# A change to a kernel

A Trainium2 kernel in raw Bass. Each change is traced through the code before it is run; then its result is given, and at the end why.

## The inputs

From the reference program:

~~~python
kernel_name = 'mk_recurrent_d1_jaxref_r4_b4a310'
~~~

The reference program's inputs, by name, type and shape:

~~~text
L0_attn_x: float32 [8, 512, 512]
L0_attn_Wq: float32 [512, 512]
L0_attn_Wk: float32 [512, 512]
L0_attn_Wv: float32 [512, 512]
L0_attn_Wo: float32 [512, 512]
L0_ffn_w_fc: float32 [2048, 512]
L0_ffn_w_proj: float32 [512, 2048]
~~~

## The kernel

This version passes the check below. Parts that the changes do not touch are left out, as marked.

~~~python
import itertools
from contextlib import ExitStack
import concourse.bass as bass
from concourse import mybir
F32 = mybir.dt.float32
F16 = mybir.dt.float16
BF16 = mybir.dt.bfloat16
ALU = mybir.AluOpType
ACT = mybir.ActivationFunctionType
AX_X = mybir.AxisListType.X
P = 128
NB, S, D = 8, 512, 512
H, DK = 16, 32
NF = DK // 2
F = 4 * D
NT = S // P
ND = D // P
FC = F // P
HS = P // NF
GH = P // DK
NG = H // GH
KS = 3 * DK
SPLITS = 3
KM = KS + SPLITS
# ... lines 25 to 47 left out
OUT_BESIDE_SCORES = (NT - OUT_EARLY) * OUT_MATMULS
BIAS_DVE = 4
LN_STEPS = 9
# ... lines 51 to 57 stand in the diff
DW = D + 2
DOWN_BESIDE_SCORES = (NT - 1) * DOWN_MATMULS
EXP_COLS = [sum(n * ((i + 1) * P + 412) if i else 940 for i, _, n in ROUNDS[:r + 1]) for r in range(NR)]
# ... lines 61 to 73 left out
LAST_BANKS = (0, 1, 2, 3)
# ... lines 75 to 77 left out
def program(nc, x, w_q, w_k, w_v, w_o, w_fc, w_proj, rope_cos, rope_sin, out, norm_row):
    with ExitStack() as ctx:
        def sb(name, shape, dt):
            return ctx.enter_context(nc.sbuf_tensor(name, shape, dt))
        def sem(name):
            return ctx.enter_context(nc.semaphore(name))
        qkT = sb("qkT", [P, 2, 2, ND, 2, 2, P], F16)
        voT = sb("voT", [P, 2, 2, ND, D], F16)
        fcT = sb("fcT", [P, ND, F], F16)
        proj_ones = sb("proj_ones", [P, FC, DW], F16)
        projT = proj_ones[:, :, 1:D + 1]
# ... lines 89 to 92 left out
        arena_f = arena[:].rearrange("p a b c -> p (a b c)")
# ... lines 94 to 115 left out
        split_buf = sb("split_buf", [P, 2, 4, S], F16)
# ... lines 117 to 129 left out
        ident16 = sb("ident16", [P, P], F16)
        ident32 = sb("ident32", [P, P], F32)
# ... lines 132 to 136 left out
        ln = sb("ln", [P, 8, NT], F32)
# ... lines 138 to 141 left out
        w_part = ln[:].rearrange("p k t -> p (k t)")[:, 0:2 * N_ABS]
        w_all = sb("w_all", [P, 6], F32)
        scl = sb("scl", [P, 20], F32)
        raw_attn = [gate_f[:, 0:ND * D].rearrange("p (c d) -> p c d", c=ND), ctxT[:].rearrange("p a b t -> p (a b t)").bitcast(F32).rearrange("p (a t) -> p a t", a=ND),
# ... lines 146 to 153 stand in the diff
        banks = ctx.enter_context(nc.psum_tensor("banks", [P, 8, 512], F32))
        banks_f = banks[:].rearrange("p b c -> p (b c)")
        banks16 = banks[:].rearrange("p b c -> p (b c)").bitcast(F16).rearrange("p (b c) -> p b c", b=8)
        st_region = [banks[:, 0:3, :].rearrange("p b c -> p (b c)"), banks[:, 3:6, :].rearrange("p b c -> p (b c)")]
        w_dma = [sem(f"w_dma{i}") for i in range(6)]
        tab_dma, ones_dma = sem("tab_dma"), sem("ones_dma")
        consts = sem("consts")
# ... lines 161 to 168 stand in the diff
        last_x_dma, last_ready = sem("last_x_dma"), sem("last_ready")
        first_x_dma = [sem(f"first_x_dma{t}") for t in range(NT)]
        resid_dma = [sem("resid_dma0"), sem("resid_dma1")]
        stack_dma = [sem("stack_dma0"), sem("stack_dma1")]
        bn_ready, mv_ready, ln_step = sem("bn_ready"), sem("mv_ready"), sem("ln_step")
        xhat_ready, row_dma, rows_dma = sem("xhat_ready"), sem("row_dma"), sem("rows_dma")
        xT_ps, xhi_ready, xlo_ready = sem("xT_ps"), sem("xhi_ready"), sem("xlo_ready")
        rope_row_ready = sem("rope_row_ready")
        qk_ps, rope_prod_ready, rope_sum_ready = sem("qk_ps"), sem("rope_prod_ready"), sem("rope_sum_ready")
# ... lines 178 to 197 left out
        S_Q, S_K, S_V, S_O, INV, EXP_SCALE, SVO = 0, 1, 2, 3, 4, 8, 9
        G_FC, G_PROJ, INV_G, DIV, INV_DIV, BIT_EPS_G, HALF_GP, MINUS_LIFT = 10, 11, 12, 13, 15, 17, 18, 19
        def col(c):
            return scl[:, c:c + 1]
        units = [("attn", m, o) for m in (2, 0, 1) for o in range(ND)]
        n_first = len(units)
        units += [("fc", o) for o in range(0, FC, 2)]
        units += [("proj", o, f) for o in (0, 2, 1, 3) for f in range(0, 4, 2)]
        n_tern = len(units) - n_first
        units += [("attn", 3, o) for o in range(ND)]
# ... lines 208 to 231 stand in the diff
            if unit[0] == "fc":
                return raw_fc[:, unit[1]:unit[1] + 2, :].rearrange("p o d -> p (o d)")
            return raw_proj[:, unit[1], unit[2] * 512:(unit[2] + 2) * 512]
        block = ctx.enter_context(nc.Block())
        @block.sync
        def _(sp):
            def load_weight(raw, w, n):
                sp.dma_start(raw, w.rearrange("(c p) d -> p c d", p=P)).then_inc(w_dma[n], 16)
# ... lines 240 to 250 stand in the diff
                sp.dma_start(resid[:, t % 2, :], x[b].rearrange("(t p) d -> t p d", p=P)[t]).then_inc(resid_dma[t % 2], 16)
            def store_result(b):
                for t in range(NT):
                    sp.wait_ge(result_ready, b * NT + t + 1)
                    sp.dma_start(out[b].rearrange("(t p) d -> t p d", p=P)[t], result[:, t, :]).then_inc(out_dma, 16)
                    if t + 2 < NT:
                        load_resid(b, t + 2)
            def store_norms(b):
                sp.wait_ge(ln_ready, b + 1)
                for t in range(NT):
                    sp.dma_start(norm_row[t * P:(t + 1) * P], norm_c[:, t:t + 1]).then_inc(row_dma, 16)
            def spread_norms(b, first=False):
                sp.wait_ge(row_dma, b * NT * 16 + NT * 16)
                if not first:
                    sp.wait_ge(invT_ready, b)
                sp.dma_start(norm_rows, norm_row.partition_broadcast(P)).then_inc(rows_dma, 16)
            def body(b, first=False, last=False):
                if not first:
                    load_resid(b - 1, 0)
                    load_resid(b - 1, 1)
                    if b == 1:
                        sp.wait_ge(xT_ps, 2 * NT)
                        load_weight(raw_attn[3], w_o, 3)
                for pair in range(4):
                    stack, heads = (q_stack, k_stack)[pair // 2], slice(HS * (pair % 2), HS * (pair % 2 + 1))
# ... lines 276 to 282 stand in the diff
                    sp.wait_ge(rot_lo_ready, b * 8 + 2 * pair + 2)
                    order = ((0, 0, 1), (0, 1, 0))[pair // 2]
                    for third, part in enumerate(order):
                        for half in range(2):
                            row = third * DK + half * NF
                            sp.dma_start(stack[row:row + NF, heads, :], split_buf[:, pair % 2, 2 * part + half, :]
                                         ).then_inc(stack_dma[pair % 2], 16)
                def load_next():
                    sp.dma_start(x_sb, x[b + 1].rearrange("(t p) d -> p t d", p=P)).then_inc(x_dma, 16)
# ... lines 292 to 295 left out
                sp.wait_ge(maxT_ready, b + 1)
                sp.dma_start(q_stack[KS:KM, :, :], maxT[:, :]).then_inc(max_dma, 16)
                if not last:
# ... lines 299 to 304 stand in the diff
            for b in range(1, NB - 1):
                body(b)
            body(NB - 1, last=True)
            sp.wait_ge(sums_read, 2 * NB)
            sp.dma_start(xhat, x[NB - 1].rearrange("(t p) d -> p t d", p=P)).then_inc(last_x_dma, 16)
            for t in range(NT):
                if t == 0:
                    sp.wait_ge(result_ready, (NB - 1) * NT + 1)
                else:
                    sp.wait_ge(last_ready, t)
                sp.dma_start(out[NB - 1].rearrange("(t p) d -> t p d", p=P)[t], result[:, t, :]).then_inc(out_dma, 16)
            sp.wait_ge(out_dma, NB * NT * 16)
        @block.tensor
        def _(pe):
# ... lines 319 to 335 stand in the diff
                pe.matmul(banks[:, bank, 0:P], w_all[:, m:m + 1].broadcast_to([P, P]), ident32[:], start=True, stop=True).then_inc(w_max_all, 1)
            def add_magnitudes(m):
                pe.wait_ge(w_abs_ready, m + 1)
# ... lines 339 to 345 stand in the diff
            def three_products(out_ap, hi_lo, n, key):
                for c in range(n):
                    for k, (a, r) in enumerate(((0, 0), (0, 1), (1, 0))):
                        lhs, rhs = hi_lo(a, r, c)
                        mm = pe.matmul(out_ap, lhs, rhs, start=(c == 0 and k == 0), stop=(c == n - 1 and k == 2))
                return mm
# ... lines 352 to 358 left out
            def late_out_projection(b):
                for t in range(OUT_EARLY, NT):
                    if t >= 2:
                        pe.wait_ge(scaled_ready, b * NT + t - 1)
                    for c in range(NG):
                        for k, (a, r) in enumerate(((0, 0), (0, 1), (1, 0))):
                            mm = pe.matmul(banks[:, 7 - t % 2, :], ctxT[:, a, c, t * P:(t + 1) * P], voT[:, 1, r, c, :],
                                           start=(c == 0 and k == 0), stop=(c == NG - 1 and k == 2))
                            if c == NG - 1 and k == 2:
                                mm.then_inc(wo_ps, 1)
                            yield
            def turn_tokens(b, t, first=False):
                if t == 0 and not first:
# ... lines 372 to 378 stand in the diff
            def last_out_products(b, t, groups):
                for c in groups:
                    for k, (a, r) in enumerate(((0, 0), (0, 1), (1, 0))):
                        mm = pe.matmul(banks[:, LAST_BANKS[t], :], ctxT[:, a, c, t * P:(t + 1) * P], voT[:, 1, r, c, :],
                                       start=(c == 0 and k == 0), stop=(c == NG - 1 and k == 2))
                return mm
# ... lines 385 to 389 left out
                for t in range(NT):
                    last_out_products(b, t, range(NG - 1, NG)).then_inc(wo_ps, 1)
            def body(b, first=False, last=False):
# ... lines 393 to 415 stand in the diff
                                       ND, "qk").then_inc(qk_ps, 1)
                        for u in TURNS_AFTER_QK[2 * pair + half] if first else []:
                            turn_weights(u, u + 1)
                        if first and (pair, half) == (1, 0):
                            add_magnitudes(0)
# ... lines 421 to 427 stand in the diff
                    i, h0, n = ROUNDS[r]
                    if S_BANKS[r % NSB] in UP_BANKS and r < NSB:
                        pe.wait_ge(sq_ready, b * FC + UP_END[S_BANKS[r % NSB]])
                    if r == 0:
                        for s in stack_dma:
                            pe.wait_ge(s, (b + 1) * 192)
                        pe.wait_ge(rope_prod_ready, b * 16 + 16)
# ... lines 435 to 448 left out
                    pe.matmul(diagonal, ident16[:], mask, start=False, stop=True).then_inc(s_ps, 1)
                for f in range(FC):
                    if f < 2:
                        pe.wait_ge(v_ready, b * NT + 4 - f)
                    elif f < NUB:
                        pe.wait_ge(rope_prod_ready, b * 16 + 12)
# ... lines 455 to 461 stand in the diff
                                           start=(c == 0 and part == 0), stop=(c == ND - 1 and part == 1))
                    mm.then_inc(fc_ps, 1)
                    for u in TURNS_IN_UP.get(f, []) if first else []:
                        turn_weights(u, u + 1)
                    if first and f == 0:
                        add_magnitudes(1)
                    if FC - EARLY <= f < FC - 1:
                        score_round(f - (FC - EARLY))
                def down():
                    for h in range(N_HALF):
# ... lines 472 to 475 left out
                        if h == 0:
                            pe.wait_ge(sq_ready, b * FC + FC - 2)
# ... lines 478 to 485 left out
                        for f in range(FC):
                            if h == 0:
                                pe.wait_ge(hid_lo_ready, b * FC + f + 1)
                            for part in range(2):
                                mm = pe.matmul(banks[:, DOWN_BANKS[h % 3], 0:cols.stop - cols.start],
                                               hid[:, part, f, t * P:(t + 1) * P], proj_ones[:, f, cols],
                                               start=(f == 0 and part == 0), stop=(f == FC - 1 and part == 1))
                            if f == FC - 1:
                                mm.then_inc(down_ps, 1)
                            yield
                    pe.wait_ge(down_kept, b * 4 + 4)
                    for part in range(2):
                        for f in range(FC):
                            mm = pe.matmul(banks[:, 7, :], hid[:, part, f, S - P:S], projT[:, f, :],
# ... lines 500 to 520 left out
                for i in range(NT):
                    mm = pe.transpose(banks16[0:SPLITS * H, 1, i * P:(i + 1) * P],
# ... lines 523 to 529 left out
                for t in range(NT):
                    mm = pe.matmul(banks[:, 6, D // 2 + 2 + t:D // 2 + 3 + t], sq_sum[:, t * P:(t + 1) * P], ones32[:], start=True, stop=True)
# ... lines 532 to 537 left out
                def scores(h):
# ... lines 539 to 547 left out
                    for j in (0, 1, 3, 2):
                        at, n = KEY_COLS[j], S - j * P
                        mm = pe.matmul(ps[:, at:at + n], k_stack[0:KM, h, j * P:(j + 1) * P], q_stack[0:KM, h, j * P:S],
                                       start=True, stop=True)
                    mm.then_inc(st_ps, 1)
                def turn_inverses():
                    pe.wait_ge(inv_split, b + 1)
                    pe.wait_ge(centred, b * NT + 1)
                    for i in range(NT):
                        mm = pe.transpose(banks16[0:SPLITS * H, 6, i * P:(i + 1) * P],
                                          inv_parts[:, i].rearrange("p s h -> p (s h)"), ident16[:])
                    mm.then_inc(invT_ps, 1)
                def weigh(g, j):
# ... lines 561 to 575 left out
                    for k in range(GH):
                        head = GH * g + k
                        mm = pe.matmul(banks[k * DK:(k + 1) * DK, 6, j * P:S], v_sb[:, j, head * DK:(head + 1) * DK],
                                       probs[:, g % 2, k, at:at + n], start=(j == 0), stop=(j == NT - 1),
                                       tile_position=(0, k * DK))
                    if j == NT - 1:
                        mm.then_inc(pv_ps, 1)
                for g in range(NG + 1):
                    for k in range(GH):
# ... lines 585 to 597 left out
                        if g == NG and not last:
                            if k == 0:
                                for t in range(3):
                                    turn_tokens(b + 1, t)
                            if k == 1:
# ... lines 603 to 616 stand in the diff
            body(NB - 1, last=True)
            last_out_projection(NB - 1)
        @block.scalar
        def _(act):
            def keep_weights(u):
                unit = units[u]
                act.wait_ge(w_turned, u + 1)
                if unit[0] != "attn":
# ... lines 625 to 650 stand in the diff
                                     accum_out=w_part[:, N_ABS * m + k:N_ABS * m + k + 1]).then_inc(w_abs_part, 1)
# ... lines 652 to 681 stand in the diff
                        if half == 0 and pair >= 2:
                            act.wait_ge(stack_dma[pair % 2], b * 192 + 96)
                        if half == 0 and pair == 0 and not first:
                            act.wait_ge(ctx_lo, b * NG)
                        nc.scalar.copy(split_buf[:, pair % 2, half, :], rope_sum[:, pair % 2, half, :]).then_inc(rot_hi_ready, 1)
                for pair in range(3):
                    for k in PROJ_SUMS_BEFORE_ROPE[pair] if first else []:
                        sum_magnitudes(1, k)
                    for n, u in enumerate(KEPT_BEFORE_ROPE[pair] if first else []):
                        keep_weights(u)
                        if pair == 2 and n == 1:
                            for k in range(5, N_ABS):
                                sum_magnitudes(1, k)
                    for u in OUT_KEPT_BEFORE_ROPE[pair] if b == 1 else []:
                        keep_weights(u)
                    split_rotated(pair)
                nc.scalar.preload_act_table(ACT.Gelu)
# ... lines 699 to 705 stand in the diff
                    nc.scalar.activation(dst, banks[:, UP_BANKS[f % NUB], :], ACT.Square, scale=col(INV_G)).then_inc(sq_ready, 1)
                for f in range(FC):
                    act.wait_ge(fc_ps, b * FC + f + 1)
                    up = banks[:, UP_BANKS[f % NUB], :]
                    nc.scalar.activation(up, up, ACT.Gelu, scale=col(G_FC)).then_inc(gelu_ready, 1)
                    for u in KEPT_IN_UP.get(f, []) if first else []:
                        keep_weights(u)
# ... lines 713 to 718 left out
                if first:
                    act.wait_ge(rowsum_ps, 1)
                    nc.scalar.copy(w_rowsum[:], banks[:, 6, :]).then_inc(rowsum_kept, 1)
                for r, (i, h0, n) in enumerate(ROUNDS):
                    keys = (i + 1) * P
                    if r in SHORT:
                        act.wait_ge(shifted, b * len(SHORT) + SHORT.index(r) + 1)
                        block = banks[:, S_BANKS[r % NSB], 0:n * keys]
                        nc.scalar.activation(block, block, ACT.Exp, scale=col(EXP_SCALE)).then_inc(short_exp, 1)
                    else:
# ... lines 729 to 732 left out
                        for k in range(n):
                            block = banks[:, S_BANKS[r % NSB], k * keys:(k + 1) * keys]
                            mm = nc.scalar.activation(block, block, ACT.Exp, scale=col(EXP_SCALE),
                                                      bias=exp_bias[:, i, h0 + k:h0 + k + 1],
                                                      accum_out=row_sum[:, i, h0 + k:h0 + k + 1])
                        mm.then_inc(sum_ready, 1)
                    kept_down = FIRST_KEEP_DOWN if first else KEEP_DOWN
                    for h in range(4):
                        if r == kept_down[h]:
                            act.wait_ge(down_ps, b * (N_HALF + 1) + h + 1)
                            first_col, n = h % 2 * (D // 2 + 1), D // 2 + 1 - h % 2
                            nc.scalar.copy(gate_sum[:, h // 2, first_col:first_col + n], banks[:, DOWN_BANKS[h % 3], 0:n]).then_inc(down_kept, 1)
                def split_context(g):
                    act.wait_ge(ctx_ready, b * NG + g + 1)
                    nc.scalar.copy(ctxT[:, 0, g, :], ctx_f32[:, g % 2, :]).then_inc(ctx_hi, 1)
                for h in range(H):
# ... lines 749 to 754 left out
                    nc.scalar.activation(probs[:, g % 2, h % GH, :], st_region[h % 2][:, 0:PROBS], ACT.Exp,
                                         scale=col(EXP_SCALE)).then_inc(probs_ready, 1)
# ... lines 757 to 761 left out
                for t in range(NT):
                    act.wait_ge(centred, b * NT + NT)
                    nc.scalar.activation(tanh_sb[:, t, :], gate[:, t, :], ACT.Tanh,
                                         scale=gate_scale[:, 0, t:t + 1]).then_inc(tanh_ready, 1)
                split_context(3)
            body(0, first=True)
            for b in range(1, NB - 1):
                body(b)
            body(NB - 1, last=True)
# ... lines 771 to 790 stand in the diff
                    dve.wait_ge(w_abs_dve, N_ABS - ABS_ACT)
                nc.vector.tensor_reduce(w_all[:, 4 + m:5 + m], w_part[:, N_ABS * m:N_ABS * (m + 1)], AX_X, ALU.add).then_inc(w_abs_ready, 1)
            def ffn_scales(m):
# ... lines 794 to 800 left out
                if m == 0:
                    step(3, nc.vector.reciprocal(col(INV_G), gamma))
                    step(4, nc.vector.scalar_tensor_tensor(col(BIT_EPS_G), col(INV_G), BIT_EPS, col(INV_G), ALU.mult, ALU.mult))
                else:
                    step(3, nc.vector.tensor_scalar(col(HALF_GP), gamma, 0.5, None, ALU.mult))
                nc.vector.reciprocal(col(INV_DIV + m), col(DIV + m)).then_inc(divisors, 1)
# ... lines 807 to 813 stand in the diff
            def scale_of(k, m, bank, floor):
                at = 3 * k + (k == 3)
                dve.wait_ge(w_max_all, k + 1)
                attn_step(at + 1, nc.vector.tensor_reduce(col(m), banks[:, bank, 0:P], AX_X, ALU.max))
                attn_step(at + 2, nc.vector.tensor_scalar(col(m), col(m), floor, None, ALU.max))
                attn_step(at + 3, nc.vector.reciprocal(col(INV + m), col(m)))
            def out_weights():
                largest(3)
                scale_of(3, 3, 6, 1e-30)
# ... lines 823 to 830 stand in the diff
                                        AX_X, ALU.add, apply_absolute_value=True).then_inc(w_abs_dve, 1)
            def first_weights():
# ... lines 833 to 865 stand in the diff
                    dve.wait_ge(first_x_dma[t], 16)
                elif t == 0:
                    dve.wait_ge(x_dma, b * 16)
# ... lines 869 to 877 left out
            def split_parts(parts, value, factor, ready, count, done):
# ... lines 879 to 884 left out
                nc.vector.tensor_tensor(parts[:, :, 2, :], part_rest[:], parts[:, :, 1, :], ALU.subtract).then_inc(done, 1)
            def scale_by_gate(b, sums, tiles, final=False):
# ... lines 887 to 889 left out
                for t in tiles:
                    dve.wait_ge(wo_ps, b * NT + t + 1)
                    nc.vector.scalar_tensor_tensor(result[:, t, :], banks[:, LAST_BANKS[t] if final else 7 - t % 2, :],
                                                   gate_scale[:, 1, t:t + 1], gate[:, t, :], ALU.mult, ALU.mult).then_inc(scaled_ready, 1)
                    if final and t:
# ... lines 895 to 903 stand in the diff
                for t in tiles:
                    dve.wait_ge(xhi_ready, b * NT + t + 1)
                    tile = xT[:, :, :, t * P:(t + 1) * P]
                    nc.vector.tensor_tensor(tile[:, 1], banks[:, X_BANKS[t], :].rearrange("p (c n) -> p c n", c=ND), tile[:, 0],
                                            ALU.subtract).then_inc(xlo_ready, 1)
            def rope_rows(b):
                dve.wait_ge(rows_dma, b * 16 + 16)
                for k in (1, 0):
                    nc.vector.tensor_tensor(rope_row[:, k, :], norm_rows, rope_tab[:, k, :], ALU.mult).then_inc(rope_row_ready, 1)
            def body(b, first=False, last=False):
# ... lines 914 to 916 left out
                for pair in range(4):
# ... lines 918 to 922 left out
                    for k, (half, table) in enumerate(((0, 0), (1, 1), (0, 1), (1, 0))):
                        nc.vector.tensor_tensor(rope_prods[:, k, :], banks[:, 2 + 2 * (pair % 2) + half, :], rope_row[:, table, :],
                                                ALU.mult).then_inc(rope_prod_ready, 1)
                    if pair >= 2:
                        dve.wait_ge(rot_lo_ready, b * 8 + 2 * (pair - 2) + 2)
                    dve.wait_ge(rope_prod_ready, b * 16 + 4 * pair + 4)
                    for half, op in enumerate((ALU.subtract, ALU.add)):
                        nc.vector.tensor_tensor(rope_sum[:, pair % 2, half, :], rope_prods[:, 2 * half, :], rope_prods[:, 2 * half + 1, :],
# ... lines 931 to 933 left out
                    if pair == 3 and first:
                        total_magnitudes(1)
# ... lines 936 to 941 stand in the diff
                    i, h0, n = ROUNDS[r]
                    return banks[:, S_BANKS[r % NSB], 0:n * (i + 1) * P].rearrange("p (h k) -> p h k", h=n)
                def maxima(r):
# ... lines 945 to 947 left out
                    if 1 <= r <= BIAS_DVE:
                        bi, bh, bn_ = ROUNDS[r - 1]
                        dve.wait_ge(max_ready, b * NR + r)
                        nc.vector.tensor_scalar(exp_bias[:, bi, bh:bh + bn_], row_max[:, bi, bh:bh + bn_], col(EXP_SCALE), -1.0,
                                                ALU.mult, ALU.mult).then_inc(exp_bias_dve, 1)
                    if r in SHORT:
                        dve.wait_ge(max_ready, b * NR + r + 1)
                        nc.vector.tensor_tensor(scores_of(r), scores_of(r),
                                                row_max[:, i, h0:h0 + n].unsqueeze(2).broadcast_to([P, n, P]),
                                                ALU.subtract).then_inc(shifted, 1)
                    if r - SUM_LAG in SHORT:
                        i, h0, n = ROUNDS[r - SUM_LAG]
                        dve.wait_ge(short_exp, b * len(SHORT) + SHORT.index(r - SUM_LAG) + 1)
# ... lines 961 to 967 stand in the diff
                    dve.wait_ge(hid_hi_ready, b * FC + f + 1)
                    nc.vector.scalar_tensor_tensor(hid[:, 1, f, :], up, col(INV_G), hid[:, 0, f, :],
                                                   ALU.mult, ALU.subtract).then_inc(hid_lo_ready, 1)
                    for u in MADE_AFTER_UP.get(f, []) if first else []:
                        round_weights(u)
                    if f >= FC - EARLY:
# ... lines 974 to 985 left out
                nc.vector.tensor_copy(maxT[:, :], banks16[0:SPLITS * H, 1, 0:S]).then_inc(maxT_ready, 1)
# ... lines 987 to 992 left out
                nc.vector.tensor_scalar(sums[:, 0:2], gate_sum[:, 0:2, 0], 1.0 / F, None, ALU.mult).then_inc(sums_read, 1)
                nc.vector.tensor_scalar(sums[:, 2:2 * NT], banks[:, 6, D // 2:D // 2 + 2 * NT - 2], 1.0 / F, None, ALU.mult).then_inc(sums_read, 1)
# ... lines 995 to 1058 left out
        def _(pool):
# ... lines 1060 to 1107 left out
            def normalise(b, first=False):
                for _ in normalise_steps(b, first):
                    pass
# ... lines 1111 to 1199 left out
~~~

## The check

Each version is built for the chip and then run in the instruction-level simulator with its race detector on. The run must end, and the outputs must be finite and agree with the reference within bounds. A version can fail by a data race, a semaphore race, a deadlock, NaN or inf, wrong values, a read of memory that it has not written, or a refusal by the build. The simulator fills memory that was never written with NaN and refuses most reads of bytes that still belong to an earlier tile.

## Change 1, to the kernel above

~~~diff
--- before.py
+++ after.py
@@ -51,7 +51,7 @@
 LN_EARLY = 6
 IN_BANK_1 = LONG.index(max(r for r in range(NR) if S_BANKS[r % NSB] == 1)) + 1
 N_ABS = 8
-ABS_ACT = 3
+ABS_ACT = 6
 DOWN_MATMULS = 2 * FC
 DOWN_BANKS = (7, 5, 6)
 N_HALF = 2 * (NT - 1)
@@ -146,8 +146,6 @@
                     v_sb[:], xhat]
         raw_fc = stacks[:].rearrange("p a h t -> p (a h t)").bitcast(F32).rearrange("p (c d) -> p c d", c=FC)
         raw_proj = arena_f[:, 0:8192].rearrange("p (c d) -> p c d", c=ND)
-        rings = [split_buf[:].rearrange("p a (b s) t -> p (a b) s t", s=2),
-                 arena_f[:, 0:2048].bitcast(F16).rearrange("p (b s t) -> p b s t", b=4, s=2)]
         rounded = [gate_f[:, 0:NT * D].rearrange("p (s c) -> p s c", s=2),
                    ctxT[:].rearrange("p a b t -> p (a b t)").bitcast(F32).rearrange("p (s c) -> p s c", s=2)]
         magnitudes = resid[:].rearrange("p a t -> p (a t)")
@@ -161,8 +159,10 @@
         w_max_ready, w_max_all = sem("w_max_ready"), sem("w_max_all")
         w_abs_part, w_abs_dve, w_abs_ready, w_abs_all = sem("w_abs_part"), sem("w_abs_dve"), sem("w_abs_ready"), sem("w_abs_all")
         attn_scl_step, ffn_scl_step = sem("attn_scl_step"), sem("ffn_scl_step")
-        w_hi_ready, w_unit_ready = sem("w_hi_ready"), sem("w_unit_ready")
-        w_turned, w_kept = sem("w_turned"), sem("w_kept")
+        fc_dma = [sem("fc_dma0"), sem("fc_dma1")]
+        attn_hi, attn_kept = sem("attn_hi"), sem("attn_kept")
+        w_unit_ready, w_turned, tern_kept = sem("w_unit_ready"), sem("w_turned"), sem("tern_kept")
+        first_xhat = sem("first_xhat")
         divisors = sem("divisors")
         rowsum_ps, rowsum_kept = sem("rowsum_ps"), sem("rowsum_kept")
         x_dma, out_dma, max_dma = sem("x_dma"), sem("out_dma"), sem("max_dma")
@@ -208,24 +208,31 @@
         n_units = len(units)
         fu = [n_first + k for k in range(n_tern)]
         ou = [n_first + n_tern + k for k in range(ND)]
-        TURNS_AFTER_V = [[4], [5], [6], [7]]
-        TURNS_AFTER_QK = [[8, 9], [10, 11], [], [], fu[0:2], fu[2:3], fu[3:4], fu[4:5]]
+        TURNS_AFTER_V = [[4], [5], [6], [7, 8]]
+        FC_SUMS_AFTER_V = [(), (0,), (1,), (2,)]
+        TURNS_AFTER_QK = [[9, 10], [11], [], [], fu[0:2], fu[2:3], fu[3:4], fu[4:5]]
         TURNS_IN_UP = {0: fu[5:7], 1: fu[7:8], 2: fu[8:10], 3: fu[10:11], 4: fu[11:12], 6: fu[12:13], 7: fu[13:14], 8: fu[14:15], 9: fu[15:16]}
         MADE_AFTER_ROPE = [fu[0:2], fu[2:5], fu[5:8], fu[8:12]]
         MADE_AFTER_UP = {3: fu[12:13], 4: fu[13:14], 5: fu[14:15], 6: fu[15:16]}
-        PROJ_SUMS_BEFORE_ROPE = [(), (0, 1, 2), (3, 4), ()]
+        PROJ_SUMS_BEFORE_ROPE = [(), (0, 1), (2, 3, 4), ()]
         KEPT_BEFORE_ROPE = [[], fu[0:2], fu[2:5], []]
         KEPT_IN_UP = {0: fu[5:7], 1: fu[7:8], 2: fu[8:10], 3: fu[10:11], 4: fu[11:12], 6: fu[12:13], 7: fu[13:14], 8: fu[14:15], 9: fu[15:16]}
         OUT_TURNS_AFTER_QK = [[], ou[0:1], ou[1:2], ou[2:3], ou[3:4], [], [], []]
         OUT_KEPT_BEFORE_ROPE = [ou[0:1], ou[1:3], ou[3:4], []]
         def turn_bank(u):
-            if u < 3:
-                return (6, 7, 5)[u]
+            if u < ND:
+                return (6, 7, 5, 4)[u]
             if n_first <= u < n_first + n_tern:
                 return 6 if u % 2 == n_first % 2 else 0 if u < n_first + 4 else 3
-            return 6 + (u + 1) % 2
-        def ring(u):
-            return rings[u >= n_first][:, u % 4]
+            return 6 + u % 2
+        def attn_order(u):
+            return u if u < n_first else u - n_tern
+        def kept_parts(u, part):
+            _, m, o = units[u]
+            src = banks[:, turn_bank(u), :].rearrange("p (c n) -> p c n", c=ND)
+            if m >= 2:
+                return [(voT[:, m - 2, part, :, o * P:(o + 1) * P], src)]
+            return [(qkT[:, m, part, :, o // 2, o % 2, :], src)]
         def rounded_unit(u):
             return rounded[u // 2 % 2][:, u % 2, :]
         def raw_part(unit):
@@ -240,11 +247,16 @@
             for t in range(NT):
                 sp.dma_start(x_sb[:, t, :], x[0].rearrange("(t p) d -> t p d", p=P)[t]).then_inc(first_x_dma[t], 16)
             load_weight(raw_attn[2], w_v, 2)
-            load_weight(raw_attn[0], w_q, 0)
-            load_weight(raw_attn[1], w_k, 1)
+            for m, w in enumerate((w_q, w_k)):
+                rows = w.rearrange("(pair h f two) d -> pair two f h d", pair=2, h=HS, f=NF)
+                for o in range(ND):
+                    sp.dma_start(raw_attn[m][:, o, :], rows[o // 2, o % 2]).then_inc(w_dma[m], 16)
             sp.dma_start(rope_tab[:, 0, :], rope_cos).then_inc(tab_dma, 16)
             sp.dma_start(rope_tab[:, 1, :], rope_sin).then_inc(tab_dma, 16)
-            load_weight(raw_fc, w_fc, 4)
+            def load_fc(half):
+                chunks = slice(half * FC // 2, (half + 1) * FC // 2)
+                sp.dma_start(raw_fc[:, chunks, :], w_fc.rearrange("(c p) d -> p c d", p=P)[:, chunks, :]).then_inc(fc_dma[half], 16)
+            load_fc(0)
             def load_resid(b, t):
                 if t >= 2:
                     sp.wait_ge(result_ready, b * NT + t - 1)
@@ -276,7 +288,7 @@
                     if pair == 0 and not first:
                         sp.wait_ge(st_ps, b * H)
                     if pair % 2 == 0 and first:
-                        sp.wait_ge(w_unit_ready, n_first + FC // 4 * (1 + pair // 2))
+                        sp.wait_ge(w_unit_ready, FC // 4 * (1 + pair // 2))
                     if pair == 2 and first:
                         for row in range(KS, KM):
                             sp.dma_start(k_stack[row:row + 1, :, :], ones16[0:H * S // P, :]).then_inc(ones_dma, 16)
@@ -299,6 +311,7 @@
                     store_norms(b + 1)
                     spread_norms(b + 1)
             store_norms(0)
+            load_fc(1)
             spread_norms(0, first=True)
             load_weight(raw_proj, w_proj, 5)
             body(0, first=True)
@@ -319,17 +332,28 @@
             pe.wait_ge(consts, 1)
             def turn_weights(first, end):
                 for u in range(first, end):
-                    pe.wait_ge(w_unit_ready, u + 1)
-                    if u >= 3:
-                        pe.wait_ge(w_kept, u - 2 if u < 5 else u if u == n_first else u - 1)
-                    if u == n_first + 5:
-                        pe.wait_ge(rope_prod_ready, 16)
-                    for k in range(8 if n_first <= u < n_first + n_tern else 0):
-                        mm = pe.transpose(banks[:, turn_bank(u) + k // 4, (k % 4) * P:(k % 4 + 1) * P],
-                                          rounded_unit(u)[:, k * P:(k + 1) * P], ident32[:])
-                    for k in range(8 if u < n_first or u >= n_first + n_tern else 0):
-                        mm = pe.transpose(banks16[:, turn_bank(u), k * P:(k + 1) * P],
-                                          ring(u)[:, k // 4, (k % 4) * P:(k % 4 + 1) * P], ident16[:])
+                    if n_first <= u < n_first + n_tern:
+                        n = u - n_first
+                        pe.wait_ge(w_unit_ready, n + 1)
+                        if n < 2:
+                            pe.wait_ge(attn_kept, n_first)
+                        else:
+                            pe.wait_ge(tern_kept, n - 1)
+                        if n == 5:
+                            pe.wait_ge(rope_prod_ready, 16)
+                        for k in range(8):
+                            mm = pe.transpose(banks[:, turn_bank(u) + k // 4, (k % 4) * P:(k % 4 + 1) * P],
+                                              rounded_unit(u)[:, k * P:(k + 1) * P], ident32[:])
+                    else:
+                        _, m, o = units[u]
+                        if o == 0:
+                            pe.wait_ge(w_dma[m], 64 if m < 2 else 16)
+                        if n_first + n_tern <= u < n_first + n_tern + 2:
+                            pe.wait_ge(tern_kept, n_tern)
+                        elif u >= ND:
+                            pe.wait_ge(attn_kept, attn_order(u) - 1 if u > ND + 1 else u - ND + 1)
+                        for c in range(ND):
+                            mm = pe.transpose(banks[:, turn_bank(u), c * P:(c + 1) * P], raw_attn[m][:, o, c * P:(c + 1) * P], ident32[:])
                     mm.then_inc(w_turned, 1)
             def spread_largest(k, m, bank):
                 pe.wait_ge(w_max_ready, k + 1)
@@ -339,7 +363,7 @@
                 pe.matmul(banks[:, 5 * m, 0:1], ones32[:].broadcast_to([P, P]), w_all[:, 4 + m:5 + m], start=True, stop=True
                           ).then_inc(w_abs_all, 1)
             def ternary_row_sums():
-                pe.wait_ge(w_kept, n_first + n_tern)
+                pe.wait_ge(tern_kept, n_tern)
                 for f in range(FC):
                     mm = pe.matmul(banks[:, 6, :], ones16[:], projT[:, f, :], start=(f == 0), stop=(f == FC - 1))
                 mm.then_inc(rowsum_ps, 1)
@@ -372,7 +396,12 @@
                     pe.wait_ge(probs_ready, b * H - 1)
                 if t == 3 and not first:
                     pe.wait_ge(probs_ready, b * H)
-                pe.wait_ge(xhat_ready, b * NT + t + 1)
+                if t == 3 and first:
+                    pe.wait_ge(attn_scl_step, 1)
+                if first and t >= 2:
+                    pe.wait_ge(first_xhat, t - 1)
+                else:
+                    pe.wait_ge(xhat_ready, b * NT + t + 1 if first else b * NT + t - 1)
                 for c in range(ND):
                     mm = pe.transpose(banks[:, X_BANKS[t], c * P:(c + 1) * P], xhat[:, t, c * P:(c + 1) * P], ident32[:])
                 mm.then_inc(xT_ps, 1)
@@ -393,23 +422,27 @@
                 for t in range(NT):
                     pe.wait_ge(xlo_ready, b * NT + t + 1)
                     if t == 0 and first:
-                        pe.wait_ge(w_kept, ND)
+                        pe.wait_ge(attn_kept, ND)
                     if t >= 2:
                         pe.wait_ge(v_ready, b * NT + t - 1)
                     three_products(banks[:, t % 2, :],
                                    lambda a, r, c: (xT[:, a, c, t * P:(t + 1) * P], voT[:, 0, r, c, :]),
                                    ND, "v").then_inc(v_ps, 1)
+                    if first and t == 0:
+                        spread_largest(1, 0, 4)
+                    if first and t == 3:
+                        spread_largest(2, 1, 5)
                     for u in TURNS_AFTER_V[t] if first else []:
                         turn_weights(u, u + 1)
-                    if first and t == 2:
-                        spread_largest(2, 1, 5)
                 if b == 1:
                     spread_largest(3, 3, 6)
                 for pair in range(4):
                     if pair >= 2:
                         pe.wait_ge(rope_prod_ready, b * 16 + 4 * (pair - 2) + 4)
                     if first:
-                        pe.wait_ge(w_kept, ND + 2 * pair + 2)
+                        pe.wait_ge(attn_kept, ND + 2 * pair + 2)
+                    if first and pair == 1:
+                        pe.wait_ge(attn_scl_step, 7)
                     for half in range(2):
                         three_products(banks[:, 2 + 2 * (pair % 2) + half, :],
                                        lambda a, r, c: (qkT[:, pair // 2, r, c, pair % 2, half, :], xT[:, a, c, :]),
@@ -421,7 +454,7 @@
                         for u in OUT_TURNS_AFTER_QK[2 * pair + half] if b == 1 else []:
                             turn_weights(u, u + 1)
                 if b == 1:
-                    pe.wait_ge(w_kept, n_units)
+                    pe.wait_ge(attn_kept, n_units - n_tern)
                 if not first:
                     out_projection(b - 1)
                 def score_round(r):
@@ -455,7 +488,7 @@
                     else:
                         pe.wait_ge(sq_ready, b * FC + f - NUB + 1)
                     if first:
-                        pe.wait_ge(w_kept, n_first + max(f // 2 + 1, 4))
+                        pe.wait_ge(tern_kept, max(f // 2 + 1, 4))
                     for c in range(ND):
                         for part in range(2):
                             mm = pe.matmul(banks[:, UP_BANKS[f % NUB], :], fcT[:, c, f * P:(f + 1) * P], xT[:, part, c, :],
@@ -603,14 +636,10 @@
                                 turn_tokens(b + 1, 3)
                     if g > 0:
                         weigh(g - 1, NT - 1)
-            spread_largest(0, 2, 1)
-            turn_weights(0, 2)
-            for t in range(2):
+            turn_weights(0, ND)
+            spread_largest(0, 2, 3)
+            for t in range(NT):
                 turn_tokens(0, t, first=True)
-            for t in range(2, NT):
-                turn_weights(t, t + 1)
-                turn_tokens(0, t, first=True)
-            spread_largest(1, 0, 4)
             body(0, first=True)
             for b in range(1, NB - 1):
                 body(b)
@@ -625,26 +654,25 @@
                     lifted = banks[:, turn_bank(u):turn_bank(u) + 2, :].rearrange("p b c -> p (b c)")
                 if unit[0] == "fc":
                     dst = fcT[:, :, unit[1] * P:(unit[1] + 2) * P].rearrange("p c (o n) -> p o c n", o=2)
-                    mm = nc.scalar.activation(dst, lifted.rearrange("p (o c n) -> p o c n", o=2, c=ND), ACT.Sign, bias=col(MINUS_LIFT))
+                    nc.scalar.activation(dst, lifted.rearrange("p (o c n) -> p o c n", o=2, c=ND), ACT.Sign, bias=col(MINUS_LIFT)
+                                         ).then_inc(tern_kept, 1)
                 elif unit[0] == "proj":
                     _, o, f = unit
-                    mm = nc.scalar.activation(projT[:, 4 * f:4 * f + 8, o * P:(o + 1) * P], lifted.rearrange("p (f n) -> p f n", f=8),
-                                              ACT.Sign, bias=col(MINUS_LIFT))
+                    nc.scalar.activation(projT[:, 4 * f:4 * f + 8, o * P:(o + 1) * P], lifted.rearrange("p (f n) -> p f n", f=8),
+                                         ACT.Sign, bias=col(MINUS_LIFT)).then_inc(tern_kept, 1)
                 else:
                     _, m, o = unit
-                    src = banks16[:, turn_bank(u), :].rearrange("p (s c n) -> p s c n", s=2, c=ND)
-                    if m >= 2:
-                        mm = nc.scalar.copy(voT[:, m - 2, :, :, o * P:(o + 1) * P], src)
-                    for part, half in [(p, h) for p in range(2) for h in range(2)] if m < 2 else []:
-                        part_src = src[:, part].rearrange("p c (h f two) -> p c f h two", h=GH, two=2)[:, :, :, :, half]
-                        dst = qkT[:, m, part, :, o // 2, half, :].rearrange("p c (f h) -> p c f h", h=HS)
-                        mm = nc.scalar.copy(dst[:, :, :, GH * (o % 2):GH * (o % 2) + GH], part_src)
-                mm.then_inc(w_kept, 1)
+                    act.wait_ge(attn_scl_step, {2: 3, 0: 6, 1: 9, 3: 13}[m])
+                    for dst, src in kept_parts(u, 0):
+                        mm = nc.scalar.activation(dst, src, ACT.Copy, scale=col(INV + m))
+                    mm.then_inc(attn_hi, 1)
             def sum_magnitudes(m, k):
                 raw = (raw_fc, raw_proj)[m].rearrange("p c d -> p (c d)")
                 width = F * D // P // N_ABS
-                if k == 0:
-                    act.wait_ge(w_dma[4 + m], 16)
+                if m == 0 and k % 4 == 0:
+                    act.wait_ge(fc_dma[k // 4], 16)
+                if m == 1 and k == 0:
+                    act.wait_ge(w_dma[5], 16)
                 if m or k:
                     act.wait_ge(w_abs_part, ABS_ACT * m + k)
                 nc.scalar.activation(magnitudes, raw[:, k * width:(k + 1) * width], ACT.Abs,
@@ -652,30 +680,31 @@
             def normalise(b, t):
                 act.wait_ge(ln_ready, b + 1)
                 nc.scalar.activation(xhat[:, t, :], x_sb[:, t, :], ACT.Identity, scale=ln[:, 6, t:t + 1],
-                                     bias=ln[:, 7, t:t + 1]).then_inc(xhat_ready, 1)
+                                     bias=ln[:, 7, t:t + 1]).then_inc(first_xhat, 1)
             def split_tokens(b, tiles=range(NT)):
                 for t in tiles:
                     act.wait_ge(xT_ps, b * NT + t + 1)
                     nc.scalar.copy(xT[:, 0, :, t * P:(t + 1) * P],
                                    banks[:, X_BANKS[t], :].rearrange("p (c n) -> p c n", c=ND)).then_inc(xhi_ready, 1)
-            for t in range(NT):
+            for t in range(2, NT):
                 normalise(0, t)
-            for u in range(2):
+            for u in range(ND):
                 keep_weights(u)
-            split_tokens(0, (0,))
-            for u in range(2, ND):
-                keep_weights(u)
-            split_tokens(0, range(1, NT))
+            split_tokens(0)
             def body(b, first=False, last=False):
                 for t in range(NT):
                     act.wait_ge(v_ps, b * NT + t + 1)
                     nc.scalar.activation(v_sb[:, t, :], banks[:, t % 2, :], ACT.Copy, scale=norm_c[:, t:t + 1]).then_inc(v_ready, 1)
                     for u in TURNS_AFTER_V[t] if first else []:
                         keep_weights(u)
-                for u in range(2 * ND, 3 * ND) if first else []:
+                    for k in FC_SUMS_AFTER_V[t] if first else ():
+                        sum_magnitudes(0, k)
+                for u in range(9, n_first) if first else []:
                     keep_weights(u)
-                    if u < 2 * ND + ABS_ACT:
-                        sum_magnitudes(0, u - 2 * ND)
+                    if u >= 10:
+                        sum_magnitudes(0, u - 7)
+                if first:
+                    sum_magnitudes(0, 5)
                 def split_rotated(pair):
                     for half in range(2):
                         act.wait_ge(rope_sum_ready, b * 8 + 2 * pair + half + 1)
@@ -699,7 +728,7 @@
                 def square(f):
                     act.wait_ge(hid_lo_ready, b * FC + f + 1)
                     if b == 1 and f == 0:
-                        act.wait_ge(w_unit_ready, n_units)
+                        act.wait_ge(w_turned, n_units)
                     if f > NSQ:
                         act.wait_ge(sq_added, b * (FC - 1) + f - NSQ)
                     dst = sq_sum[:] if f == 0 else squares[f % NSQ]
@@ -771,20 +800,18 @@
         @block.vector
         def _(dve):
             def largest(m):
-                dve.wait_ge(w_dma[m], 16)
+                dve.wait_ge(w_dma[m], 64 if m < 2 else 16)
                 nc.vector.tensor_reduce(w_all[:, m:m + 1], raw_attn[m].rearrange("p c d -> p (c d)"), AX_X, ALU.max,
                                         apply_absolute_value=True).then_inc(w_max_ready, 1)
             def attn_step(k, ins):
                 ins.then_inc(attn_scl_step, 1)
                 dve.wait_ge(attn_scl_step, k)
-            def split_weights(u):
+            def keep_low(u):
                 _, m, o = units[u]
-                if 4 <= u:
-                    dve.wait_ge(w_turned, u - 3)
-                nc.vector.tensor_scalar(ring(u)[:, 0, :], raw_attn[m][:, o, :], col(INV + m), None, ALU.mult).then_inc(w_hi_ready, 1)
-                dve.wait_ge(w_hi_ready, u + 1 if u < n_first else u + 1 - n_tern)
-                nc.vector.scalar_tensor_tensor(ring(u)[:, 1, :], raw_attn[m][:, o, :], col(INV + m), ring(u)[:, 0, :],
-                                               ALU.mult, ALU.subtract).then_inc(w_unit_ready, 1)
+                dve.wait_ge(attn_hi, attn_order(u) + 1)
+                for (dst, src), (high, _) in zip(kept_parts(u, 1), kept_parts(u, 0)):
+                    mm = nc.vector.scalar_tensor_tensor(dst, src, col(INV + m), high, ALU.mult, ALU.subtract)
+                mm.then_inc(attn_kept, 1)
             def total_magnitudes(m):
                 dve.wait_ge(w_abs_part, ABS_ACT + N_ABS * m)
                 if m == 0:
@@ -807,7 +834,9 @@
                 dve.wait_ge(divisors, m + 1)
             def round_weights(u):
                 k, m = u - n_first, int(units[u][0] == "proj")
-                if k >= 4:
+                if k < 4:
+                    dve.wait_ge(w_turned, n_first)
+                else:
                     dve.wait_ge(w_turned, u - 3)
                 nc.vector.tensor_scalar(rounded_unit(u), raw_part(units[u]), col(INV_DIV + m), LIFT,
                                         ALU.mult, ALU.add).then_inc(w_unit_ready, 1)
@@ -823,8 +852,6 @@
                 attn_step(14, nc.vector.tensor_tensor(col(SVO), col(S_V), col(S_O), ALU.mult))
                 nc.vector.tensor_scalar(gate_scale[:, 1, :], gate_scale[:, 0, :], col(SVO), None, ALU.mult).then_inc(ffn_step, 1)
                 dve.wait_ge(ffn_step, 7)
-                for u in ou:
-                    split_weights(u)
             def absolute_sum(k):
                 width = F * D // P // N_ABS
                 nc.vector.tensor_reduce(w_part[:, k:k + 1], raw_fc.rearrange("p c d -> p (c d)")[:, k * width:(k + 1) * width],
@@ -833,33 +860,32 @@
                 nc.vector.memset(col(MINUS_LIFT), -LIFT)
                 statistics(0)
                 largest(2)
-                scale_of(0, 2, 1, 1e-30)
+                normalise(0, range(2))
+                scale_of(0, 2, 3, 1e-30)
                 for u in range(ND):
-                    split_weights(u)
+                    keep_low(u)
+                split_tokens(0, (0, 1))
                 largest(0)
-                split_tokens(0, (0,))
+                split_tokens(0, (2,))
                 scale_of(1, 0, 4, 1e-12)
-                split_weights(ND)
-                split_tokens(0, (1, 2))
-                split_weights(ND + 1)
                 split_tokens(0, (3,))
-                for u in range(ND + 2, 2 * ND):
-                    split_weights(u)
+                keep_low(ND)
                 largest(1)
+                keep_low(ND + 1)
+                keep_low(ND + 2)
                 scale_of(2, 1, 5, 1e-12)
-                for u in range(2 * ND, 3 * ND - 2):
-                    split_weights(u)
-                dve.wait_ge(w_dma[4], 16)
-                for k in range(ABS_ACT, N_ABS - 2):
-                    absolute_sum(k)
-                for u in range(3 * ND - 2, 3 * ND):
-                    split_weights(u)
+                keep_low(ND + 3)
+                keep_low(ND + 4)
+                dve.wait_ge(tab_dma, 32)
+                rope_rows(0)
+                dve.wait_ge(fc_dma[1], 16)
+                keep_low(ND + 5)
+                absolute_sum(N_ABS - 2)
+                keep_low(ND + 6)
+                absolute_sum(N_ABS - 1)
+                keep_low(ND + 7)
                 attn_step(10, nc.vector.scalar_tensor_tensor(col(EXP_SCALE), col(S_Q), DK ** -0.5 / ROPE_SHRINK ** 2, col(S_K),
                                                              ALU.mult, ALU.mult))
-                dve.wait_ge(tab_dma, 32)
-                rope_rows(0)
-                for k in range(N_ABS - 2, N_ABS):
-                    absolute_sum(k)
                 total_magnitudes(0)
             def token_statistics(b, t):
                 if b == 0:
@@ -895,9 +921,9 @@
                         dve.wait_ge(last_x_dma, 16)
                         dve.wait_ge(scaled_ready, b * NT + t + 1)
                         nc.vector.tensor_tensor(result[:, t, :], result[:, t, :], xhat[:, t, :], ALU.add).then_inc(last_ready, 1)
-            def normalise(b):
+            def normalise(b, tiles=range(NT)):
                 dve.wait_ge(ln_ready, b + 1)
-                for t in range(NT):
+                for t in tiles:
                     nc.vector.tensor_scalar(xhat[:, t, :], x_sb[:, t, :], ln[:, 6, t:t + 1], ln[:, 7, t:t + 1],
                                             ALU.mult, ALU.add).then_inc(xhat_ready, 1)
             def split_tokens(b, tiles=range(NT)):
@@ -936,6 +962,8 @@
                         ffn_scales(1)
                     for u in MADE_AFTER_ROPE[pair] if first else []:
                         round_weights(u)
+                    for u in OUT_KEPT_BEFORE_ROPE[pair] if b == 1 else []:
+                        keep_low(u)
                 if not first:
                     scale_by_gate(b - 1, b * 8 + 8, range(OUT_EARLY))
                 def scores_of(r):
@@ -961,7 +989,7 @@
                         nc.vector.tensor_reduce(row_sum[:, i, h0:h0 + n], scores_of(r - SUM_LAG), AX_X, ALU.add).then_inc(short_summed, 1)
                 for f in range(FC):
                     if f % (FC // 2) == 0 and first:
-                        dve.wait_ge(w_unit_ready, n_first + n_tern - (0 if f else n_tern // 4))
+                        dve.wait_ge(w_unit_ready, n_tern - (0 if f else n_tern // 4))
                     dve.wait_ge(gelu_ready, b * FC + f + 1)
                     up = banks[:, UP_BANKS[f % NUB], :]
                     nc.vector.tensor_scalar(hid[:, 0, f, :], up, col(INV_G), None, ALU.mult).then_inc(hid_hi_ready, 1)
~~~

### Trace

1. Hunks in order.
 - `ABS_ACT` goes from 3 to 6.
 - `rings` are removed.
 - New semaphores are `fc_dma`, `attn_hi`, `attn_kept`, `tern_kept` and `first_xhat`.
 - Turn and sum schedules are edited; `turn_bank` becomes (6,7,5,4), then `6 + u % 2`; `kept_parts` is added.
 - w_q and w_k load through four permuted DMAs each; w_fc loads in two halves; the sync wait on `w_unit_ready` is renumbered.
 - `turn_weights` transposes raw fp32 attention weights, with new waits.
 - Ternary row sums wait on `tern_kept`; `turn_tokens` gets a new xhat count.
 - The PE body moves `spread_largest` and adds `attn_scl_step` waits.
 - The PE start is reordered.
 - ACT scales and keeps the high parts; DVE keeps the low parts from PSUM. ACT normalises tiles 2 and 3, DVE tiles 0 and 1.
 - DVE `first_weights` is reordered, `split_weights` is gone, and `keep_low` is called in b == 1.

2. Constants. `n_first` = 12, `n_tern` = 8 + 8 = 16, `n_units` = 32, `ou` = 28..31. `attn_order(28)` = 12.

3. Do the magnitude sums still add up? ACT does k = 0,1,2 after V, then 3 and 4 at u = 10 and 11, then 5: six increments. DVE does 6 and 7, matching `N_ABS - ABS_ACT` = 2. For m = 1, ACT does 0,1, then 2,3,4, then 5..7: the total is 14 = 6 + 8. Each `w_part` column is written once. k = 0 waits on half 0 and k = 4 on half 1, and each sum covers two chunks of raw_fc. The sums close.

4. Permuted loads. `rows[o // 2, o % 2]` is [16, 8, 512], 128 rows into [128, 512], the same kind of reshape as the stack DMAs in reverse. Four DMAs of 16 give 64, and `largest` and `turn_weights` wait for 64. Partition f*8+h matches the old destination `(f h)`. The load is complete before use.

5. xhat counts. DVE gives 2 in batch 0. Batch 1 then adds four, so tile t needs 2 + t + 1 = t + 3 = 4 + t - 1. The formula `b * NT + t - 1` gives exactly that. Tiles 2 and 3 of batch 0 use `first_xhat` 1 and 2. These agree.

6. `attn_scl_step` numbers. `scale_of(0)` takes 1..3, `scale_of(1)` 4..6, `scale_of(2)` 7..9, EXP_SCALE 10, `scale_of(3)` 11..13. ACT waits {2:3, 0:6, 1:9, 3:13}, the reciprocal's step each time. ACT Copy with a column scale is already used for `v_sb`.

7. Banks for u < 12. Units 0..3 use 6,7,5,4. u = 4 waits `attn_kept` 1 (unit 0, bank 6), u = 5 waits 2 (unit 1, bank 7), u = 6 waits 5 (unit 4), and u = 11 waits 10 (unit 9). `attn_kept` is incremented by DVE after its low-part read, and that read waits on `attn_hi`. ACT and DVE therefore never share a bank unordered here.

8. Spread results in batch 0. Bank 3 is written by `spread_largest(0, 2, 3)`, and token tile 3 waits `attn_scl_step` 1, the DVE reduce of it. Bank 4 is written by `spread_largest(1, 0, 4)` after `attn_kept` 4; bank 5 by the third. Pair 1 of QK writes 4 and 5 after `attn_scl_step` 7, the reduce of bank 5. Each spread result is read before it is overwritten.

9. Deadlock in the start? PE V at t = 0 needs `attn_kept` 4 and xlo 1, which DVE gives before `largest(0)`. `scale_of(1)` waits for PE after V 0. `keep_low(4)` needs ACT after `v_ready` 1. `largest(1)` comes before `keep_low(5)`, and PE at t = 3 spreads before turning 7 and 8; turn 8 needs `attn_kept` 7, and `keep_low(6)` comes before `scale_of(2)`. No cycle appears.

10. Ternary units. n = 0 and 1 wait `attn_kept` 12; n = 2 waits `tern_kept` 1, the reader of n = 0 in the same banks. `round_weights` for k < 4 waits `w_turned` 12, after which gate_f and ctxT hold no raw weight PE still needs.

11. Output weights in b == 1. PE runs `spread_largest(3, 3, 6)`: it waits `w_max_ready` 4, then writes `banks[:, 6, 0:P]` and increments `w_max_all`. DVE `scale_of(3, 3, 6, 1e-30)` waits for `w_max_all` 4 and reads `banks[:, 6, 0:P]`, giving `attn_scl_step` 11. Does anything hold PE off bank 6 until then? `OUT_TURNS_AFTER_QK[1]` is `ou[0:1]`, so u = 28 is turned after pair 0, half 1, and `turn_bank(28)` = 6 + 28 % 2 = 6.

12. Waits of PE between the two. Pair 0 has no `rope_prod_ready` wait (only `pair >= 2`). The `attn_kept` and `attn_scl_step` 7 waits are under `first`. `three_products` has none. In `turn_weights(28)`, `w_dma[3]` ≥ 16 was already met before `largest(3)`, and `tern_kept` ≥ 16 was met in batch 0. The old code waited `w_unit_ready, u + 1`, raised by `split_weights`, which ran behind `scale_of(3)` on DVE; that wait is gone, and unit 28 formerly sat in bank 7.

13. Could an earlier wait imply the reduce? V's `xlo_ready` and `v_ready` waits precede the spread matmul, and the DVE reduce needs the spread's `w_max_all`, so they cannot cover it. The first transpose of u = 28 writes columns 0:128 of bank 6, exactly what DVE reads. The pair 0 products in between, 24 matmuls of 512 columns, make it late in time but do not order it. The Trainium skill's PSUM page says that two engines on one bank and quadrant need a semaphore guard and the hardware does not arbitrate.

14. Keeping unit 28: ACT waits step 13 and `w_turned`, so its read is sound. `square` waits for `w_turned` 32. The data read by the reduce is the only unguarded item; in likely timing the values stay right, so the fault is the missing order.

15. Weighing. The counts, scale steps and batch 0 banks hold. The printed lines leave a write-after-read on bank 6 between the DVE reduce of `scale_of(3)` and the PE transpose of unit 28 with no semaphore path, on every schedule. No NaN, refusal or cycle was found ahead of it. The forecast is a race report on PSUM bank 6 in batch 1.

Verdict before the run: it fails with a data race (chance of passing: 12 in 100).

### Result

The version failed with a data race.

~~~text
PsumBankConflict: PSUM bank conflict (core 0): PE WRITE(banks) and the earlier DVE READ(banks) both use PSUM bank 6, partitions 0-31, and nothing orders them: the earlier instruction is DVE instruction #239 and engine PE is only synchronized with DVE instructions through #238.
Prior Instruction I-11379 : DVE TensorReduce wait:S[w_max_all]>=4 out=[dt.float32@scl_set+3:[[20, 128], [1, 1]]] in=[dt.float32@banks_set+3072:[[4096, 128], [1, 128]]] op=AluOpType.max axis=AxisListType.X  update:S[attn_scl_step]++1
Current Instruction I-1808 :  PE Matmult wait:S[tern_kept]>=16 out=[dt.float32@banks_set+3072:[[4096, 128], [1, 128]]] in=[dt.float32@ident32_set:[[128, 128], [1, 128]], dt.float32@xh_buf_set:[[2048, 128], [1, 128]]] start_tensor_calc=True stop_tensor_calc=True is_transpose=True tile_size=(128, 128) tile_position=(0, 0) 
~~~

## Trying a fix

Steps 11 to 13 found it: the message's DVE TensorReduce #239, with update S[attn_scl_step], is the first reduce of `scale_of(3, 3, 6, 1e-30)`; PE's unit 28 transpose knows DVE only through #238. That reduce raises `attn_scl_step` to 11, so `turn_weights` must wait for 11.

~~~diff
--- before.py
+++ after.py
@@ -351,4 +351,5 @@
                         if n_first + n_tern <= u < n_first + n_tern + 2:
                             pe.wait_ge(tern_kept, n_tern)
+                            pe.wait_ge(attn_scl_step, 11)
                         elif u >= ND:
                             pe.wait_ge(attn_kept, attn_order(u) - 1 if u > ND + 1 else u - ND + 1)
~~~

The wait puts the unit 28 transpose after the DVE reduce of bank 6. No cycle should follow: the reduce needs `w_max_all` 4, which PE raises before pair 0, and the old `w_unit_ready` wait lay behind the same scale. Steps 12 and 13 only follow 11, so the count is safe. The remaining risk is a later hazard in batch 1, likely around the reuse of `xhat` in left-out code. Chance of passing: 85 in 100.

The patched version passed the check.

The run confirms that the wait for `attn_scl_step` 11 closes the reported pair; the patched version was not run on a chip. The patch cures the fault: the transpose now follows the completed reduce of bank 6. For unit 29 the same wait adds nothing, since PE has already met it for unit 28. The missing order between that reduce and PE's first output turn, which the patch supplies, is the fault itself. The forecast's left-out `xhat` reuse, marked likely, brought no report.

## Why change 1 failed

The deciding rule is from the Trainium skill's PSUM page: two engines on one bank and quadrant need a semaphore guard, because the hardware does not arbitrate.

Before the change, the order came through the data: the turn waited on `w_unit_ready`, which `split_weights` raised behind `scale_of` on DVE. Turning the raw weights instead took away that need and, with it, the order.

A chip is therefore exposed: overlap raises `PSUM_COLLISION`, and a late reduce would take its maximum over transposed weights.

The trace in hindsight. The forecast was right, and steps 11 to 13 decided it. Recounted: 12 + 16 = 28, 6 + 28 % 2 = 6, `at` = 10 so the reduce is step 11, and 2 × 12 = 24 products lie between. Step 8 rests partly on the unprinted `X_BANKS` in taking token tile 3 as the user of bank 3. The trace named no second fault, and none showed.

To carry over. When a change drops a wait or moves work to other PSUM banks, list for each bank and quadrant the last access by another engine, including small scratch reductions, and find the waits that order the next access after it.
